# A change to a kernel

A Trainium2 kernel in raw Bass. Each change is traced through the code before it is run; then its result is given, and at the end why.

## The inputs

The reference program's inputs, by name, type and shape:

~~~text
x: float32 [128, 64, 384]
adj: float32 [128, 64, 64]
L0_gnn_Wl: float32 [2, 384, 384]
L0_gnn_bl: float32 [2, 384]
L0_gnn_Ws: float32 [2, 384, 384]
L0_gnn_bs: float32 [2, 384]
L0_gnn_Wr: float32 [2, 384, 384]
L0_gnn_br: float32 [2, 384]
L0_gnn_ln_w: float32 [2, 384]
L0_gnn_ln_b: float32 [2, 384]
L1_gnn_W_left: float32 [2, 384, 384]
L1_gnn_W_right: float32 [2, 384, 384]
L1_gnn_W_lin: float32 [2, 384, 384]
L1_gnn_b_lin: float32 [2, 384]
L1_gnn_ln_a: float32 [2, 384]
L1_gnn_ln_b: float32 [2, 384]
L2_gnn_Wq: float32 [384, 384]
L2_gnn_Wk: float32 [384, 384]
L2_gnn_Wv: float32 [384, 384]
L2_gnn_bv: float32 [384]
L2_gnn_Wo: float32 [384, 384]
L2_gnn_bo: float32 [384]
L3_gnn_Wq: float32 [384, 384]
L3_gnn_bq: float32 [384]
L3_gnn_Wk: float32 [384, 384]
L3_gnn_bk: float32 [384]
L3_gnn_Wv: float32 [384, 384]
L3_gnn_bv: float32 [384]
L3_gnn_beta: float32 []
~~~

## The kernel

This version passes the check below. Parts that the changes do not touch are left out, as marked.

~~~python
from contextlib import ExitStack
import concourse.bass as bass
from concourse import mybir
F32 = mybir.dt.float32
F32R = mybir.dt.float32r
ALU = mybir.AluOpType
ACT = mybir.ActivationFunctionType
AX = mybir.AxisListType
P = 128
S = 64
D = 384
KC = D // P
T = 4
R = T * P
GRAPHS = R // S
H = 12
HD = D // H
HP = P // HD
PAIRS = H // 2
Q = S // 2
DEN = D
DV = D + 1
RING = 4
# ... lines 24 to 26 left out
class Steps:
    def __init__(self, eng, sem, per_body):
        self.eng, self.sem, self.per_body = eng, sem, per_body
# ... lines 30 to 35 left out
    def after(self, ins):
        self.eng.wait_ge(self.sem, self.mark(ins))
# ... lines 38 to 41 left out
def split_weights(sh, eng, part, first, end):
    for k in range(first, end):
# ... lines 44 to 46 left out
        else:
            eng.wait_ge(sh.whi_done, k + 1)
            eng.tensor_tensor(sh.wlo[SLOT[k]][:, :, :], sh.stage[k % 2][:, :, :], sh.whi[SLOT[k]][:, :, :],
                              ALU.subtract).then_inc(sh.w_ready, 1)
# ... lines 51 to 54 left out
        sync.dma_start(sh.stage[k % 2][:, :, :], sh.w_dram[k]).then_inc(sh.w_in[k % 2], 16)
def rows_pass(nc, sh, groups, first_weight, x_in, x_out, adj_d, adjt_d, vec_d):
    iters = groups // 2
    nvec = 3
# ... lines 59 to 64 stand in the diff
        if i:
            return 0, 0
        return min(9 + 2 * s, 15), min(11 + 2 * s, 15)
    with ExitStack() as ctx:
        def sb(name, shape, dt=F32):
            return ctx.enter_context(nc.sbuf_tensor("l1_" + name, shape, dt))
# ... lines 71 to 79 stand in the diff
        dt_ = sb("dt", [P, T, S])
        craw = sb("craw", [P, T, DV])
        val = sb("val", [P, T, DV])
        adjt = [sb(f"adjt{a}", [P, T, S]) for a in "ab"]
        mask = [sb(f"mask{a}", [P, T, 2, 2, Q]) for a in "ab"]
        adjn = [sb(f"adjn{a}", [P, T, S]) for a in "ab"]
        sides = sb("sides", [P, KC, GRAPHS, 2, 2, Q])
        ut = sb("ut", [P, T, 2, 2, Q])
# ... lines 88 to 90 left out
        fstats = sb("fstats", [P, T, 6])
        faggr = sb("faggr", [P, T, 2])
        ring = [ctx.enter_context(nc.psum_tensor(f"l1_ring{k}", [P, 512], F32)) for k in range(RING)]
# ... lines 94 to 103 stand in the diff
        t_done = sem("t_done")
        ab_done = sem("ab_done")
        fb_done = sem("fb_done")
        f_done = sem("f_done")
        hi_done = sem("hi_done")
        lo_done = sem("lo_done")
        u_done = sem("u_done")
        mx_done = sem("mx_done")
        e_done = sem("e_done")
        ml_done = sem("ml_done")
        ml_evac = sem("ml_evac")
        v_done = sem("v_done")
        v_evac = sem("v_evac")
        d_done = sem("d_done")
# ... lines 118 to 129 left out
        dve_steps = sem("dve_steps")
        final_steps = sem("final_steps")
        pool_steps = sem("pool_steps")
# ... lines 133 to 141 stand in the diff
                    for tile, src in ((adjt[a], adjt_d), (adjn[a], adj_d)):
                        sync.dma_start(tile[S * b:S * b + S, :, :], src[l][b][g]).then_inc(adj_loaded[a], 16)
            def load_vectors(l):
# ... lines 145 to 159 stand in the diff
            for n in range(4 * iters):
# ... lines 161 to 171 stand in the diff
                    sync.wait_ge(d_done, n + 1)
                    load_adj(n + 2)
            store(groups - 1)
            for a in range(2):
# ... lines 176 to 188 stand in the diff
            def products(n, w):
                hi, lo = hhi[n % 2], hlo[n % 2]
                return [(hh, ww, c) for hh, ww in ((hi, sh.whi[w]), (hi, sh.wlo[w]), (lo, sh.whi[w])) for c in range(KC)]
            def values(n, w, ks):
                for k in ks:
                    pe.wait_ge(c_evac, T * n)
                    if k >= 2:
# ... lines 196 to 202 stand in the diff
                pe.wait_ge(hi_done, KC * (n + 1))
                for k in range(2 * KC):
                    w, m = SLOT[w0 + k // KC], k % KC
                    if k >= RING:
                        pe.wait_ge(ml_evac, 2 * KC * n + k - RING + 1)
                    elif k == 3:
                        pe.wait_ge(c_evac, T * n)
                    terms = products(n, w)
                    for j, (hh, ww, c) in enumerate(terms):
                        if k == 0 and hh is hlo[n % 2]:
                            pe.wait_ge(lo_done, KC * n + c + 1)
                        mm = nc.tensor.matmul(ring[k % RING][:, :], ww[:, c, m * P:(m + 1) * P], hh[:, c, :],
                                              start=(j == 0), stop=(j == len(terms) - 1))
                    mm.then_inc(ml_done, 1)
# ... lines 217 to 223 stand in the diff
                            for half in range(2):
# ... lines 225 to 238 stand in the diff
                            rows = slice(S * b, S * b + S)
                            mm = nc.tensor.matmul(context_banks[out][S * y:S * y + S, 0:DV], dt_[rows, t, :],
# ... lines 241 to 247 stand in the diff
                if s % 2 == 0:
# ... lines 249 to 267 stand in the diff
                    act.wait_ge(u_done, n)
                    nc.scalar.activation(sides[:, k % KC, :, :, 1 - k // KC, :],
                                         ring[k % RING][:, :].rearrange("p (g h i) -> p g h i", h=2, i=Q), ACT.Copy)\
                        .then_inc(ml_evac, 1)
            def context_out(n):
                for k, t in enumerate(context_order(n)):
# ... lines 274 to 286 stand in the diff
            steps = Steps(dve, dve_steps, 0)
            fsteps = Steps(dve, final_steps, 0)
            steps.begin(0)
            fsteps.begin(0)
            def high_parts(n):
# ... lines 292 to 303 stand in the diff
                dve.wait_ge(u_done, n + 1)
                dve.wait_ge(mask_done, n + 1)
                dve.wait_ge(e_done, n)
                steps.after(nc.vector.tensor_tensor(ut[:, :, :, :, :].rearrange("p t h w i -> p (t h w i)"), scores[:, :],
                                                    mask[a][:, :, :, :, :].rearrange("p t h w i -> p (t h w i)"), ALU.mult))
                nc.vector.tensor_tensor(ut[:, :, :, 0, :], ut[:, :, :, 0, :], ut[:, :, :, 1, :], ALU.add).then_inc(mx_done, 1)
            def deltas(n):
# ... lines 311 to 313 left out
                nc.vector.tensor_tensor(dt_[:, :, :], e[:, :, :], adjt[a][:, :, :], ALU.mult).then_inc(d_done, 1)
            def normalise(n):
# ... lines 316 to 326 left out
                nc.vector.tensor_scalar(VAR, VAR, float(D) / (D - 1), None, ALU.mult).then_inc(v_ready, 1)
                dve.wait_ge(pow_done, n + 1)
                steps.after(nc.vector.tensor_scalar(RSTD, RSTD, 1e-3, None, ALU.add))
                steps.after(nc.vector.reciprocal(RSTD, RSTD))
                steps.after(nc.vector.tensor_tensor(AA, RSTD, REC, ALU.mult))
                dve.wait_ge(z0_done, T * n)
                nc.vector.scalar_tensor_tensor(BB, aggr[:, :, 0], -1.0, AA, ALU.mult, ALU.mult).then_inc(ab_done, 1)
            def apply(n):
# ... lines 335 to 338 left out
                for t in range(T):
                    nc.vector.tensor_scalar(z[a][:, t, :], craw[:, t, 0:D], AA[:, t:t + 1], BB[:, t:t + 1],
                                            ALU.mult, ALU.add).then_inc(z0_done, 1)
# ... lines 342 to 348 stand in the diff
                    elif t < T - 1:
                        fsteps.after(ins)
                    else:
# ... lines 352 to 354 left out
                fsteps.after(ins)
            def final_stats(g):
                for t in range(T):
                    ins = nc.vector.bn_aggr(faggr[:, t, :], fstats[:, t, :])
                fsteps.after(ins)
                nc.vector.tensor_scalar(FV, faggr[:, :, 1], 1e-5, None, ALU.add).then_inc(fv_ready, 1)
            def final_apply(g, a):
                dve.wait_ge(fpow_done, g + 1)
                nc.vector.scalar_tensor_tensor(FB, faggr[:, :, 0], -1.0, FR, ALU.mult, ALU.mult).then_inc(fb_done, 1)
# ... lines 364 to 368 left out
            nc.vector.memset(scores[:, :], 0.0)
            nc.vector.memset(val[:, :, DEN:DEN + 1], 1.0).then_inc(cleared, 1)
# ... lines 371 to 373 left out
            for n in range(4 * iters):
# ... lines 375 to 379 left out
                for m, g, a in done:
                    final_sum(m, g, a)
                    final_stats(g)
# ... lines 383 to 391 stand in the diff
                normalise(n)
                apply(n)
            final_sum(4 * iters - 1, groups - 1, 1)
            final_stats(groups - 1)
            final_apply(groups - 1, 1)
        @block.gpsimd
        def _(pool):
            steps = Steps(pool, pool_steps, 0)
            steps.begin(0)
            def low_parts(n):
# ... lines 402 to 408 stand in the diff
                                               sh.tri[:, k:k + 1, :].rearrange("p k (h i) -> p k h i", h=2)
                                               .broadcast_to([P, T, 2, Q]), ALU.mult)
            def final_power(g):
# ... lines 412 to 414 left out
            def masks(n):
                a = n % 2
                pool.wait_ge(adj_loaded[a], 64 * (n // 2 + 1))
                pool.wait_ge(mx_done, max(n - 1, 0))
# ... lines 419 to 423 left out
            for n in range(4 * iters):
# ... lines 425 to 437 left out
                for t in range(T):
                    pool.wait_ge(z0_done, T * n + t + 1)
                    steps.after(nc.gpsimd.tensor_tensor(z[a][:, t, :], z[a][:, t, :], vec[:, l, GAIN, :], ALU.mult))
                    nc.gpsimd.tensor_tensor(z[a][:, t, :], z[a][:, t, :], vec[:, l, SHIFT, :], ALU.add).then_inc(z_done, 1)
            final_power(groups - 1)
def first_pass(nc, sh, groups, xt_in, x_in, x_out, adjt_d, vec_d, row_d, col_d):
    iters = groups // 2
    passes = 4 * iters
    RW = R + S
    NPROJ, NROW = 12, 8
    scale = float(D) ** -0.5
    def from_x(n):
        return n % 4 < 2
    def group(n):
        return 2 * (n // 4) + n % 2
# ... lines 453 to 456 left out
    with ExitStack() as ctx:
        tag = "l0_"
        def sb(name, shape, dt=F32):
            return ctx.enter_context(nc.sbuf_tensor(tag + name, shape, dt))
        def sem(name):
            return ctx.enter_context(nc.semaphore(tag + name))
        def bank(name):
            return ctx.enter_context(nc.psum_tensor(tag + name, [P, 512], F32))
        vec = sb("vec", [P, 2, 3, D])
# ... lines 466 to 469 left out
        zf = [sb(f"zf{a}", [P, T, D]) for a in "ab"]
        hf = sb("hf", [P, KC, RW])
        hhi = sb("hhi", [P, KC, RW], F32R)
        hlo = sb("hlo", [P, KC, RW], F32R)
# ... lines 474 to 476 left out
        val = sb("val", [P, GRAPHS, DV])
        vdiag = sb("vdiag", [P, T, DV])
        ediag = sb("ediag", [P, T, S])
        adjt = [sb(f"adjt{a}", [P, GRAPHS, S]) for a in "ab"]
        mask = [sb(f"mask{a}", [P, GRAPHS, S]) for a in "ab"]
        dmask = [sb(f"dmask{a}", [P, T, S]) for a in "ab"]
# ... lines 483 to 487 left out
        ring = [bank(f"ring{k}") for k in range(RING)]
        uu, et = bank("uu"), bank("et")
        cbank = [bank(f"ctx{k}") for k in range(2)]
# ... lines 491 to 495 left out
        x_loaded = sem("x_loaded")
        adj_loaded = [sem(f"adj_loaded{a}") for a in "ab"]
        stored = [sem(f"stored{a}") for a in "ab"]
        cleared = sem("cleared")
        t_done = sem("t_done")
        f_done = sem("f_done")
        hi_done = sem("hi_done")
        lo_done = sem("lo_done")
        u_done = sem("u_done")
        mx_done = sem("mx_done")
# ... lines 506 to 508 left out
        v_evac = sem("v_evac")
        vd_evac = sem("vd_evac")
        vd_done = sem("vd_done")
        d_done = sem("d_done")
# ... lines 513 to 530 left out
        def _(sync):
            def load_xt(g):
                sync.dma_start(hf[:, :, :], xt_in[g]).then_inc(xt_loaded, 16)
# ... lines 534 to 537 left out
            def load_x(g):
                sync.dma_start(x[:, :, :], x_in[g]).then_inc(x_loaded, 16)
            def load_vectors(l):
                for k in range(3):
                    sync.dma_start(vec[:, l, k, :], vec_d[l][k]).then_inc(vec_in[l], 16)
# ... lines 543 to 586 left out
        def _(pe):
            def scores(n):
# ... lines 589 to 593 left out
                for t in range(T):
                    for c in range(KC):
                        for b in range(2):
                            graph = slice((2 * t + b) * S, (2 * t + b + 1) * S)
                            mm = nc.tensor.matmul(uu[S * b:S * b + S, t * S:(t + 1) * S], hf[:, c, graph],
                                                  hf[:, c, graph], start=(c == 0), stop=(c == KC - 1))
                mm.then_inc(u_done, 1)
            def value(n, k):
# ... lines 602 to 605 left out
                for j, (hh, ww, c) in enumerate(terms):
# ... lines 607 to 610 left out
                    mm = nc.tensor.matmul(ring[k % RING][:, 0:D], hh[:, c, first:first + P], ww[:, c, :],
                                          start=(j == 0), stop=(j == len(terms) - 1))
                mm.then_inc(v_done, 1)
            def turn_rows(n, c, bank):
                pe.wait_ge(z0_done, T * (n - 1))
                for t in range(T):
                    mm = nc.tensor.transpose(bank[:, t * P:(t + 1) * P], zh[:, t, c * P:(c + 1) * P], sh.ident[:, :])
                mm.then_inc(t_done, 1)
            def turn_e(n):
                pe.wait_ge(e_done, n + 1)
                pe.wait_ge(d_done, n)
                for t in range(T):
                    mm = nc.tensor.transpose(et[:, t * P:(t + 1) * P], e[:, t, :, :].rearrange("p b j -> p (b j)"),
                                             sh.ident[:, :])
                mm.then_inc(et_done, 1)
            def context(n):
                pe.wait_ge(d_done, n + 1)
                pe.wait_ge(v_evac, NROW * (n + 1))
                for t in range(T):
                    pe.wait_ge(c_evac, max(T * n + t - 1, 0))
                    for b in range(2):
                        mm = nc.tensor.matmul(cbank[t % 2][S * b:S * b + S, 0:DV], dt_[:, 2 * t + b, :], val[:, 2 * t + b, :],
# ... lines 633 to 738 left out
        def _(dve):
            steps = Steps(dve, dve_steps, 0)
# ... lines 741 to 770 left out
            def values_out(n, ks):
                for k in ks:
# ... lines 773 to 775 left out
                    for b in range(2):
                        half = slice(S * b, S * b + S)
                        ins = nc.vector.tensor_tensor(val[half, (g + b) % GRAPHS, 0:D], ring[k % RING][half, 0:D],
# ... lines 779 to 791 left out
            def final_sum(g, half):
# ... lines 793 to 796 left out
                for t in (2 * half, 2 * half + 1):
                    ins = nc.vector.scalar_tensor_tensor(z[:, t, :], z[:, t, :], 0.0, x[:, t, :], ALU.max, ALU.add)
# ... lines 799 to 804 left out
            def final_variance(g):
# ... lines 806 to 810 left out
                nc.vector.tensor_scalar(FV, faggr[:, :, 1], 1e-5, None, ALU.add).then_inc(fv_ready, 1)
            def final_shift(g):
                dve.wait_ge(fpow_done, g + 1)
                nc.vector.scalar_tensor_tensor(FB, faggr[:, :, 0], -1.0, FR, ALU.mult, ALU.mult).then_inc(fb_done, 1)
            nc.vector.memset(vdiag[:, :, DEN:DEN + 1], 1.0)
            nc.vector.memset(val[:, :, DEN:DEN + 1], 1.0).then_inc(cleared, 1)
# ... lines 817 to 853 left out
        def _(pool):
            steps = Steps(pool, pool_steps, 0)
            steps.begin(0)
            def low_parts(n):
                for c in range(KC):
                    pool.wait_ge(hi_done, KC * n + c + 1)
                    nc.gpsimd.tensor_tensor(hlo[:, c, :], hf[:, c, :], hhi[:, c, :], ALU.subtract).then_inc(lo_done, 1)
            def masks(n):
                g, a = group(n), n % 2
                pool.wait_ge(adj_loaded[a], 32 * (g // 2 + 1))
                pool.wait_ge(d_done, max(n - 1, 0))
# ... lines 865 to 869 left out
                for b in range(2):
                    half = slice(S * b, S * b + S)
                    ins = nc.gpsimd.tensor_tensor(dmask[a][half, :, :], by_tile(adjt[a][half, :, :])[:, :, S * b:S * b + S],
# ... lines 873 to 880 left out
            def gain_shift(n):
# ... lines 882 to 886 left out
                for t in range(T):
                    pool.wait_ge(pool_steps, gained[t])
                    nc.gpsimd.tensor_tensor(z[:, t, :], z[:, t, :], rowvec[:, 1, :], ALU.add).then_inc(z_done, 1)
# ... lines 890 to 922 left out
def heads_pass(nc, sh, groups, x_ins, x_outs, adj_d, rowvec_d, colvec_d, beta_d):
    slots = 2 * groups
    scales = (float(D) ** -0.5, float(HD) ** -0.5)
    UNITS = KC * T // 2
    HO = HD + 1
    def project(n):
        return 0 <= n < groups
    def weight(n, k):
        return SLOT[(12 if project(n) else 16) + k]
    def weights_of_slot(n):
        return min(15 + 2 * n, 19), min(17 + 2 * n, 19)
    with ExitStack() as ctx:
        def sb(name, shape, dt=F32):
            return ctx.enter_context(nc.sbuf_tensor("h_" + name, shape, dt))
        def sem(name):
            return ctx.enter_context(nc.semaphore("h_" + name))
        def bank(name):
            return ctx.enter_context(nc.psum_tensor("h_" + name, [P, 512], F32))
# ... lines 941 to 943 left out
        x = [sb(f"x{a}", [P, T, D]) for a in "ab"]
        z = [sb(f"z{a}", [P, T, D]) for a in "ab"]
        hhi = sb("hhi", [P, KC, R], F32R)
        hlo = sb("hlo", [P, KC, R], F32R)
        q = sb("q", [P, KC, R])
        keys = sb("keys", [P, KC, GRAPHS, 2, S])
        halves = sb("halves", [P, 2])
# ... lines 951 to 961 stand in the diff
        aggr = sb("aggr", [P, T, 2])
        o = sb("o", [P, T, D])
        ohi = sb("ohi", [P, T, KC, P], F32R)
        olo = sb("olo", [P, T, KC, P], F32R)
        ring = [bank(f"ring{k}") for k in range(2)]
        scores = ctx.enter_context(nc.psum_tensor("h_scores", [P, HP, T, S], F32))
        pt = [bank(f"pt{k}") for k in range(2)]
        ot = [bank(f"ot{k}") for k in range(2)]
# ... lines 970 to 975 stand in the diff
        adj_loaded = [sem(f"adj_loaded{a}") for a in "ab"]
        stored = [sem(f"stored{a}") for a in "ab"]
        cleared = sem("cleared")
        t_done = sem("t_done")
        hi_done = sem("hi_done")
        lo_done = sem("lo_done")
# ... lines 982 to 984 left out
        v_evac = sem("v_evac")
        s_done = sem("s_done")
        s_evac = sem("s_evac")
        mx_done = sem("mx_done")
        sub_done = sem("sub_done")
        exp_done = sem("exp_done")
        pt_done = sem("pt_done")
# ... lines 992 to 996 left out
        olo_done = sem("olo_done")
        w_done = sem("w_done")
        w_evac = sem("w_evac")
# ... lines 1000 to 1007 left out
        def _(sync):
            def load_x(n, half):
                g, tiles = n % groups, slice(T // 2 * half, T // 2 * (half + 1))
                if not project(n):
                    sync.wait_ge(stored[g % 2], 16 * (g // 2 + 1))
                sync.dma_start(x[n % 2][:, tiles, :], x_ins[n // groups][g][:, tiles, :]).then_inc(x_loaded[n % 2], 16)
# ... lines 1014 to 1017 left out
            def store(n):
                sync.wait_ge(y_done, n + 1)
                sync.dma_start(x_outs[n // groups][n % groups], z[n % 2][:, :, :]).then_inc(stored[n % 2], 16)
# ... lines 1021 to 1032 left out
            for n in range(slots):
                if n:
                    if n + 1 < slots:
# ... lines 1036 to 1039 left out
                        sync.wait_ge(s_evac, UNITS * n)
# ... lines 1041 to 1043 left out
            for a in range(2):
                sync.wait_ge(stored[a], 16 * groups)
        @block.tensor
        def _(pe):
            def rows_turned(n, cs):
                pe.wait_ge(x_loaded[n % 2], 32 * (n // 2 + 1))
                for c in cs:
                    if project(n - 2):
                        pe.wait_ge(olo_done, T * (n - 2) + c + 1)
                    elif c < 2:
# ... lines 1054 to 1056 left out
                    for t in range(T):
                        mm = nc.tensor.transpose(row_banks[c][:, t * P:(t + 1) * P], x[n % 2][:, t, c * P:(c + 1) * P],
                                                 sh.ident[:, :])
                    mm.then_inc(t_done, 1)
            def query_key(n, k):
                w, m = weight(n, k % 2), k // 2
# ... lines 1063 to 1069 stand in the diff
                    if k == 0:
                        pe.wait_ge(lo_done, KC * n + c + 1)
                    for j, (ww, hh) in enumerate(((sh.whi[w], hhi), (sh.whi[w], hlo), (sh.wlo[w], hhi))):
                        mm = nc.tensor.matmul(ring[k % 2][:, :], ww[:, c, m * P:(m + 1) * P], hh[:, c, :],
                                              start=(c == 0 and j == 0), stop=(c == KC - 1 and j == 2))
                mm.then_inc(qk_done, 1)
            def row_major(hi, lo, w, out):
                terms = [(hh(c), ww[:, c, :]) for hh, ww in ((hi, sh.whi[w]), (hi, sh.wlo[w]), (lo, sh.whi[w]))
                         for c in range(KC)]
                for j, (lhs, rhs) in enumerate(terms):
                    mm = nc.tensor.matmul(out, lhs, rhs, start=(j == 0), stop=(j == len(terms) - 1))
                return mm
            def value(n, t):
                if t < 2:
                    pe.wait_ge(qk_evac, 2 * KC * n + 5 + t)
                else:
                    pe.wait_ge(v_evac, T * n + t - 1)
# ... lines 1087 to 1089 left out
            def chunk_scores(n, c):
                pe.wait_ge(qk_evac, 2 * KC * n + 2 * c + 2)
                pe.wait_ge(s_evac, UNITS * n + 2 * c)
                for t in range(T):
                    for b in range(2):
                        g, out = 2 * t + b, slice(S * b, S * b + S)
                        for r in range(2):
                            heads = slice(S * r, S * r + S)
                            mm = nc.tensor.matmul(scores[out, 2 * r:2 * r + 2, t, :], q[heads, c, g * S:(g + 1) * S],
                                                  keys[heads, c, g, :, :],
                                                  start=True, stop=True)
                mm.then_inc(s_done, 1)
            def probs_turned(n, t):
                prob = probs[n % 2]
                pe.wait_ge(exp_done, UNITS * n + 2 * KC - 1 + t // 2)
                for half in range(2):
                    if t:
                        pe.wait_ge(pt_evac, 2 * (T * n + t) - 1 + half)
                    elif n + 1 < slots:
                        pe.wait_ge(lo_done, KC * (n + 1) + half + 1)
                    else:
                        pe.wait_ge(pt_evac, 2 * T * n)
                    for j in range(PAIRS // 2):
                        m = PAIRS // 2 * half + j
                        mm = nc.tensor.transpose(pt[half][:, j * P:(j + 1) * P],
                                                 prob[:, m // 2, t, m % 2 * 2:m % 2 * 2 + 2, :].rearrange("p h j -> p (h j)"),
                                                 sh.ident[:, :])
                    mm.then_inc(pt_done, 1)
            def output(n, t):
                pe.wait_ge(pt_evac, 2 * (T * n + t + 1))
                pe.wait_ge(v_evac, T * n + t + 1)
                pe.wait_ge(n_done, max(T * n + t - 1, 0))
# ... lines 1122 to 1128 stand in the diff
                        mm = nc.tensor.matmul(ot[t % 2][rows, 2 * m * HO:2 * (m + 1) * HO], probt[t % 2][:, m, rows],
                                              val[:, 2 * t + b, m, :, :].rearrange("p h f -> p (h f)"),
                                              start=True, stop=True)
                mm.then_inc(o_done, 1)
            def outputs_turned(n, ts):
                for t in ts:
                    pe.wait_ge(n_done, T * n + t + 1)
                    pe.wait_ge(pt_evac, 2 * T * (n + 1))
                    for c in range(KC):
                        mm = nc.tensor.transpose(output_banks[t][:, c * P:(c + 1) * P], o[:, t, c * P:(c + 1) * P],
                                                 sh.ident[:, :])
                    mm.then_inc(ot_done, 1)
            def result(n, t):
# ... lines 1142 to 1150 stand in the diff
            for k in range(2 * KC):
                query_key(0, k)
            chunk_scores(0, 0)
# ... lines 1154 to 1196 left out
        def _(act):
            def high_parts(n):
                for c in range(KC):
                    act.wait_ge(t_done, KC * n + c + 1)
                    act.wait_ge(v_done, T * n)
                    nc.scalar.activation(hhi[:, c, :], row_banks[c][:, :], ACT.Copy).then_inc(hi_done, 1)
            def query_key(n, k):
# ... lines 1204 to 1206 left out
                if k % 2 == 0:
                    if project(n):
                        ins = nc.scalar.activation(q[:, c, :], ring[0][:, :], ACT.Copy)
                    else:
                        ins = nc.scalar.activation(q[:, c, :], ring[0][:, :], ACT.Identity, bias=colvec[:, 0, c:c + 1])
                else:
                    for h in range(2):
                        ins = nc.scalar.activation(keys[:, c, :, h, :], ring[1][:, :].rearrange("p (g j) -> p g j", j=S),
                                                   ACT.Identity, scale=halves[:, h:h + 1],
                                                   bias=keycol[:, n // groups, h, c:c + 1])
                ins.then_inc(qk_evac, 1)
# ... lines 1218 to 1225 stand in the diff
                    act.wait_ge(w_done, T * n)
                    nc.scalar.activation(ohi[:, t, :, :].rearrange("p c j -> p (c j)"), output_banks[t][:, 0:D], ACT.Copy)\
                        .then_inc(ohi_done, 1)
            def probs_out(n, t):
                act.wait_ge(o_done, max(T * n + t - 1, 0))
                for half in range(2):
                    act.wait_ge(pt_done, 2 * (T * n + t) + half + 1)
                    nc.scalar.activation(probt[t % 2][:, PAIRS // 2 * half:PAIRS // 2 * (half + 1), :]
                                         .rearrange("p m i -> p (m i)"), pt[half][:, 0:PAIRS // 2 * P], ACT.Copy)\
# ... lines 1235 to 1281 left out
        def _(dve):
            steps = Steps(dve, dve_steps, 0)
            steps.begin(0)
            def low_parts(n):
                for c in range(KC):
                    dve.wait_ge(hi_done, KC * n + c + 1)
                    nc.vector.tensor_tensor(hlo[:, c, :], row_banks[c][:, :], hhi[:, c, :], ALU.subtract).then_inc(lo_done, 1)
            def maxima(n, k):
# ... lines 1290 to 1309 stand in the diff
                bank = ring[t % 2]
                dve.wait_ge(v_done, T * n + t + 1)
                dve.wait_ge(o_done, max(T * (n - 1) + t + 1, 0))
                src = bank[:, 0:D].rearrange("p (m q f) -> p m q f", q=2, f=HD)
                for b in range(2):
                    rows = slice(S * b, S * b + S)
                    for p in range(2):
                        ins = nc.vector.tensor_tensor(val[S * p:S * p + S, 2 * t + b, :, p, 0:HD], src[rows, :, p, :],
                                                      bias[rows, :, p, :], ALU.add)
                ins.then_inc(v_evac, 1)
            def additive_mask(n):
                dve.wait_ge(adj_loaded[n % 2], 32 * (n // 2 + 1))
                if not project(n):
                    m = adjp[n % 2][:, :, :]
                    ins = nc.vector.tensor_scalar(off, m, 0.0, 1.0, ALU.is_gt, ALU.subtract)
                    steps.after(ins)
                    steps.after(nc.vector.tensor_scalar(m, m, beta[:, 0:1], None, ALU.mult))
                    steps.after(nc.vector.scalar_tensor_tensor(m, off, 9e15, m, ALU.mult, ALU.add))
            def divide(n, t):
                out = ot[t % 2][:, 0:H * HO].rearrange("p (h f) -> p h f", f=HO)
# ... lines 1330 to 1333 left out
                else:
                    dve.wait_ge(stored[n % 2], 16 * (n // 2))
                    dst = z[n % 2][:, t, :]
# ... lines 1337 to 1343 stand in the diff
                for t in ts:
                    dve.wait_ge(ohi_done, T * n + t + 1)
                    nc.vector.tensor_tensor(olo[:, t, :, :].rearrange("p c j -> p (c j)"), output_banks[t][:, 0:D],
                                            ohi[:, t, :, :].rearrange("p c j -> p (c j)"), ALU.subtract).then_inc(olo_done, 1)
# ... lines 1348 to 1354 stand in the diff
                    dve.wait_ge(w_evac, T * (n + 1))
                else:
                    dve.wait_ge(x_used, 2 * n + 2)
                for t in range(T):
                    ins = nc.vector.bn_stats(stats[:, t, :], z[n % 2][:, t, :])
                steps.after(ins)
                for t in range(T):
                    ins = nc.vector.bn_aggr(aggr[:, t, :], stats[:, t, :])
                steps.after(ins)
                dve.wait_ge(y_done, n)
                nc.vector.tensor_scalar(FV, aggr[:, :, 1], 1e-5, None, ALU.add).then_inc(fv_ready, 1)
            def final_shift(n):
                dve.wait_ge(fpow_done, n + 1)
                nc.vector.scalar_tensor_tensor(FB, aggr[:, :, 0], -1.0, FR, ALU.mult, ALU.mult).then_inc(fb_done, 1)
            nc.vector.memset(halves[:, :], 0.0)
            nc.vector.memset(keycol[:, :, :, :], 0.0)
            nc.vector.memset(val[:, :, :, :, :], 0.0).then_inc(cleared, 1)
# ... lines 1372 to 1429 left out
            final_shift(slots - 1)
        @block.gpsimd
        def _(pool):
# ... lines 1433 to 1442 stand in the diff
                    if project(n):
                        pool.wait_ge(stored[n % 2], 16 * (n // 2))
                        ins = nc.gpsimd.tensor_tensor(z[n % 2][:, t, :], x[n % 2][:, t, :], rowvec[:, 1, :], ALU.add)
                    else:
                        pool.wait_ge(n_done, T * n + t + 1)
                        ins = nc.gpsimd.tensor_tensor(z[n % 2][:, t, :], z[n % 2][:, t, :], x[n % 2][:, t, :], ALU.add)
# ... lines 1449 to 1477 left out
def shared(nc, ctx, early, weights, consts):
    sh = Shared()
    def sb(name, shape, dt=F32):
        return ctx.enter_context(nc.sbuf_tensor(name, shape, dt))
    def sem(name):
        return ctx.enter_context(nc.semaphore(name))
# ... lines 1484 to 1499 left out
    with nc.Block() as block:
        @block.sync
        def _(sync):
            for dst, src in zip((sh.ident, sh.tri, sh.sides, sh.power), consts):
                sync.dma_start(dst[:], src).then_inc(sh.const_in, 16)
# ... lines 1505 to 1509 left out
    half = np.arange(P) // S
# ... lines 1511 to 1514 left out
def build(nc, a):
    groups = a["x"].shape[0] // GRAPHS
# ... lines 1517 to 1571 left out
~~~

## The check

Each version is built for the chip and then run in the instruction-level simulator with its race detector on. The run must end, and the outputs must be finite and agree with the reference within bounds. A version can fail by a data race, a semaphore race, a deadlock, NaN or inf, wrong values, a read of memory that it has not written, or a refusal by the build. The simulator fills memory that was never written with NaN and refuses most reads of bytes that still belong to an earlier tile. The race detector takes semaphore waits and drains, with what follows from them, as order. Queue order serves between TensorE's matmuls and transposes, except in the row-tile case below; on another engine it does not order a compute instruction's write after an earlier compute instruction's read, whatever the distance. It also counts as data races, when nothing orders them, two engines on one PSUM bank and 32-partition quadrant, reads included; two matmuls from different row tiles of one tiling mode into one bank and quadrant; and two Pool instructions in which different Q7 cores both read or both write the same 16 partitions, the cores being counted from each operand's start partition. A wait on an engine's compute instruction covers its earlier compute instructions. Most reads of SBUF or PSUM bytes last written under another tensor's name are refused, padding included.

## Change 1, to the kernel above

~~~diff
--- before.py
+++ after.py
@@ -59,6 +59,10 @@
     GAIN, SHIFT = 1, 2
     NPROJ = NROW = 4
     scale = float(D) ** -0.5
+    def from_x(n):
+        return n % 4 < 2
+    def group(n):
+        return 2 * (n // 4) + n % 2
     def context_order(n):
         return (0, 1, 2, 3) if n % 4 < 2 else (0, 2, 1, 3)
     def weights_of_slot(i, s):
@@ -71,9 +75,9 @@
         def sem(name):
             return ctx.enter_context(nc.semaphore("l1_" + name))
         vec = sb("vec", [P, 2, nvec, D])
-        x = [sb(f"x{a}", [P, T, D]) for a in "ab"]
+        x = [sb(f"x{a}", [P, T, D]) for a in "abc"]
         z = [sb(f"z{a}", [P, T, D]) for a in "ab"]
-        hf = sb("hf", [P, KC, R])
+        hf = [sb(f"hf{a}", [P, KC, R]) for a in "ab"]
         hhi = [sb(f"hhi{a}", [P, KC, R], F32R) for a in "ab"]
         hlo = [sb(f"hlo{a}", [P, KC, R], F32R) for a in "ab"]
         e = sb("e", [P, T, S])
@@ -94,10 +98,12 @@
         scores = ctx.enter_context(nc.psum_tensor("l1_scores", [P, 512], F32))
         cbank = [ctx.enter_context(nc.psum_tensor(f"l1_ctx{k}", [P, 512], F32)) for k in range(3)]
         context_banks = (*cbank, ring[3])
+        def value_bank(n, k):
+            return cbank[2] if k == 3 and from_x(n) else cbank[k % 2]
         DENS, REC, VAR, RSTD, AA, BB = (small[:, k, :] for k in range(6))
         FV, FR, FB = (small[:, k, :] for k in range(6, 9))
         vec_in = [sem(f"vec_in{l}") for l in range(2)]
-        x_loaded = [sem(f"x_loaded{a}") for a in "ab"]
+        x_loaded = [sem(f"x_loaded{a}") for a in "abc"]
         adj_loaded = [sem(f"adj_loaded{a}") for a in "ab"]
         stored = [sem(f"stored{a}") for a in "ab"]
         cleared = sem("cleared")
@@ -133,9 +139,9 @@
         block = ctx.enter_context(nc.Block())
         @block.sync
         def _(sync):
-            def load_x(a, g, half):
+            def load_x(g, half):
                 tiles = slice(T // 2 * half, T // 2 * (half + 1))
-                sync.dma_start(x[a][:, tiles, :], x_in[g][:, tiles, :]).then_inc(x_loaded[a], 16)
+                sync.dma_start(x[g % 3][:, tiles, :], x_in[g][:, tiles, :]).then_inc(x_loaded[g % 3], 16)
             def load_adj(n):
                 g, l, a = 2 * (n // 4) + n % 2, n % 4 // 2, n % 2
                 for b in range(2):
@@ -145,15 +151,17 @@
                 for k in range(nvec):
                     sync.dma_start(vec[:, l, k, :], vec_d[l][k]).then_inc(vec_in[l], 16)
             for half in range(2):
-                load_x(0, 0, half)
+                load_x(0, half)
             load_adj(0)
             load_weights(sh, sync, 9, 11)
             load_vectors(0)
             for half in range(2):
-                load_x(1, 1, half)
+                load_x(1, half)
             load_adj(1)
             load_vectors(1)
             load_weights(sh, sync, 11, 15)
+            for half in range(2):
+                load_x(2, half)
             def store(g):
                 sync.wait_ge(y_done, g + 1)
                 sync.dma_start(x_out[g], z[g % 2][:, :, :]).then_inc(stored[g % 2], 16)
@@ -161,11 +169,11 @@
                 i, s = n // 4, n % 4
                 done = [2 * i] if s == 3 else [2 * i - 1] if s == 0 and i else []
                 for g in done:
-                    if g + 2 < groups:
+                    if g + 3 < groups:
                         sync.wait_ge(x_half, g + 1)
-                        load_x(g % 2, g + 2, 0)
+                        load_x(g + 3, 0)
                         sync.wait_ge(x_used, g + 1)
-                        load_x(g % 2, g + 2, 1)
+                        load_x(g + 3, 1)
                     store(g)
                 if n + 2 < 4 * iters:
                     sync.wait_ge(mask_done, n + 1)
@@ -176,13 +184,17 @@
                 sync.wait_ge(stored[a], 16 * iters)
         @block.tensor
         def _(pe):
-            def transposes(n, a, src_x, i):
-                if src_x:
-                    pe.wait_ge(x_loaded[a], 32 * (i + 1))
+            def transposes(n):
+                g = group(n)
+                if from_x(n):
+                    pe.wait_ge(x_loaded[g % 3], 32 * (g // 3 + 1))
+                    src = x[g % 3]
                 else:
                     pe.wait_ge(z_done, T * (n - 1))
-                src = x[a] if src_x else z[a]
+                    src = z[n % 2]
                 for c in range(KC):
+                    if n:
+                        pe.wait_ge(ml_evac, 2 * KC * (n - 1) + (5, 6, 3)[c])
                     for t in range(T):
                         mm = nc.tensor.transpose(ring[c][:, t * P:(t + 1) * P], src[:, t, c * P:(c + 1) * P], sh.ident[:, :])
                     mm.then_inc(t_done, 1)
@@ -196,7 +208,7 @@
                         pe.wait_ge(v_evac, NROW * n + k - 1)
                     terms = products(n, w)
                     for j, (hh, ww, c) in enumerate(terms):
-                        mm = nc.tensor.matmul(cbank[k % 2][:, 0:D], hh[:, c, k * P:(k + 1) * P], ww[:, c, :],
+                        mm = nc.tensor.matmul(value_bank(n, k)[:, 0:D], hh[:, c, k * P:(k + 1) * P], ww[:, c, :],
                                               start=(j == 0), stop=(j == len(terms) - 1))
                     mm.then_inc(v_done, 1)
             def projections(n, w0):
@@ -217,7 +229,7 @@
             def pair_scores(n):
                 pe.wait_ge(cleared, 1)
                 pe.wait_ge(ml_evac, 2 * KC * (n + 1))
-                pe.wait_ge(d_done, n)
+                pe.wait_ge(mx_done, n)
                 for t in range(T):
                     for c in range(KC):
                         for b in range(2):
@@ -225,14 +237,14 @@
                                 g, first = 2 * t + b, S * b + Q * half
                                 mm = nc.tensor.matmul(
                                     scores[first:first + Q, t * P + Q * half:t * P + Q * half + 3 * Q],
-                                    hf[:, c, g * S + Q * half:g * S + Q * half + Q],
+                                    hf[n % 2][:, c, g * S + Q * half:g * S + Q * half + Q],
                                     sides[:, c, g, :, :, :].rearrange("p h w i -> p (h w i)")[:, Q * half:Q * half + 3 * Q],
                                     start=(c == 0), stop=(c == KC - 1))
                 mm.then_inc(u_done, 1)
             def context(n):
                 pe.wait_ge(d_done, n + 1)
-                pe.wait_ge(v_evac, NROW * (n + 1))
                 for p in range(2):
+                    pe.wait_ge(v_evac, NROW * n + 3 + p)
                     for y in range(2):
                         for b in range(2):
                             t, out = (2 * y + p, 2 * p + b) if n % 4 < 2 else (2 * p + y, 2 * b + p)
@@ -241,7 +253,7 @@
                                                   val[rows, t, :], start=True, stop=True)
                     mm.then_inc(c_done, 1)
             pe.wait_ge(sh.const_in, sh.const_count)
-            transposes(0, 0, True, 0)
+            transposes(0)
             for n in range(4 * iters):
                 i, s, last = n // 4, n % 4, n + 1 == 4 * iters
                 w0 = first_weight + 3 * (s // 2)
@@ -249,19 +261,20 @@
                     pe.wait_ge(sh.w_ready, w0 + 3)
                 projections(n, w0)
                 values(n, SLOT[w0 + 2], range(0, 2))
+                if not last:
+                    transposes(n + 1)
                 pair_scores(n)
-                if not last:
-                    transposes(n + 1, (n + 1) % 2, s in (0, 3), i + (s == 3))
                 values(n, SLOT[w0 + 2], range(2, 4))
                 context(n)
         @block.scalar
         def _(act):
-            def chunks(n, from_x):
+            def chunks(n):
                 for c in range(KC):
                     act.wait_ge(t_done, KC * n + c + 1)
-                    act.wait_ge(u_done, n)
-                    act.wait_ge(lo_done, max(KC * (n - 1) + c + 1, 0))
-                    nc.scalar.activation(hf[:, c, :], ring[c][:, :], ACT.Copy if from_x else ACT.Relu).then_inc(f_done, 1)
+                    act.wait_ge(u_done, max(n - 1, 0))
+                    act.wait_ge(lo_done, max(KC * (n - 2) + c + 1, 0))
+                    nc.scalar.activation(hf[n % 2][:, c, :], ring[c][:, :], ACT.Copy if from_x(n) else ACT.Relu)\
+                        .then_inc(f_done, 1)
             def projections_out(n):
                 for k in range(2 * KC):
                     act.wait_ge(ml_done, 2 * KC * n + k + 1)
@@ -274,13 +287,13 @@
                     act.wait_ge(c_done, 2 * n + k // 2 + 1)
                     act.wait_ge(z0_done, T * n)
                     nc.scalar.activation(craw[:, t, :], context_banks[t][:, 0:DV], ACT.Copy).then_inc(c_evac, 1)
-            chunks(0, True)
+            chunks(0)
             for n in range(4 * iters):
                 projections_out(n)
+                if n + 1 < 4 * iters:
+                    chunks(n + 1)
                 act.wait_ge(mx_done, n + 1)
                 nc.scalar.activation(e[:, :, :].rearrange("p t (h i) -> p t h i", h=2), ut[:, :, :, 0, :], ACT.Exp, scale=scale).then_inc(e_done, 1)
-                if n + 1 < 4 * iters:
-                    chunks(n + 1, n % 4 in (0, 3))
                 context_out(n)
         @block.vector
         def _(dve):
@@ -292,12 +305,12 @@
                 for c in range(KC):
                     dve.wait_ge(f_done, KC * n + c + 1)
                     dve.wait_ge(v_done, max(NPROJ * (n - 1), 0))
-                    nc.vector.tensor_copy(hhi[n % 2][:, c, :], hf[:, c, :]).then_inc(hi_done, 1)
+                    nc.vector.tensor_copy(hhi[n % 2][:, c, :], hf[n % 2][:, c, :]).then_inc(hi_done, 1)
             def values_out(n, l, ks):
                 for k in ks:
                     dve.wait_ge(v_done, NPROJ * n + k + 1)
                     dve.wait_ge(c_done, 2 * n)
-                    nc.vector.tensor_tensor(val[:, k, 0:D], cbank[k % 2][:, 0:D], vec[:, l, 0, :], ALU.add)\
+                    nc.vector.tensor_tensor(val[:, k, 0:D], value_bank(n, k)[:, 0:D], vec[:, l, 0, :], ALU.add)\
                         .then_inc(v_evac, 1)
             def one_side(n):
                 i, a = n // 4, n % 2
@@ -342,7 +355,7 @@
             def final_sum(n, g, a):
                 for t in range(T):
                     dve.wait_ge(z_done, T * n + t + 1)
-                    ins = nc.vector.scalar_tensor_tensor(z[a][:, t, :], z[a][:, t, :], 0.0, x[a][:, t, :], ALU.max, ALU.add)
+                    ins = nc.vector.scalar_tensor_tensor(z[a][:, t, :], z[a][:, t, :], 0.0, x[g % 3][:, t, :], ALU.max, ALU.add)
                     if t == T // 2 - 1:
                         ins.then_inc(x_half, 1)
                         dve.wait_ge(x_half, g + 1)
@@ -383,9 +396,9 @@
                 values_out(n, l, range(0, 2))
                 for m, g, a in done:
                     final_apply(g, a)
-                one_side(n)
                 if n + 1 < 4 * iters:
                     high_parts(n + 1)
+                one_side(n)
                 values_out(n, l, [2])
                 deltas(n)
                 values_out(n, l, [3])
@@ -402,7 +415,7 @@
                 for c in range(KC):
                     pool.wait_ge(hi_done, KC * n + c + 1)
                     pool.wait_ge(v_done, max(NPROJ * (n - 1), 0))
-                    nc.gpsimd.tensor_tensor(hlo[n % 2][:, c, :], hf[:, c, :], hhi[n % 2][:, c, :], ALU.subtract)\
+                    nc.gpsimd.tensor_tensor(hlo[n % 2][:, c, :], hf[n % 2][:, c, :], hhi[n % 2][:, c, :], ALU.subtract)\
                         .then_inc(lo_done, 1)
             def side(out, adjacency, k):
                 return nc.gpsimd.tensor_tensor(out, adjacency[:, :, :].rearrange("p t (h i) -> p t h i", h=2),
@@ -951,11 +964,12 @@
         keycol = sb("keycol", [P, 2, 2, KC])
         val = sb("val", [P, GRAPHS, PAIRS, 2, HO])
         probs = [sb(f"prob{a}", [P, KC, T, HP, S]) for a in "ab"]
+        logits = sb("logits", [P, KC, HP, T, S])
         probt = [sb(f"probt{k}", [P, PAIRS, P]) for k in range(2)]
         adjp = [sb(f"adjp{a}", [P, T, S]) for a in "ab"]
         off = sh.stage[1][:, 0, 0:T * S].rearrange("p (t j) -> p t j", t=T)
-        mx = sb("mx", [P, KC, T, HP])
-        amx = [sb(f"amx{a}", [P, KC, T, HP]) for a in "ab"]
+        mx = sb("mx", [P, KC, HP, T])
+        amx = [sb(f"amx{a}", [P, KC, HP, T]) for a in "ab"]
         rec = sb("rec", [P, T, H])
         small = sb("small", [P, 3, T])
         stats = sb("stats", [P, T, 6])
@@ -970,6 +984,7 @@
         FV, FR, FB = (small[:, k, :] for k in range(3))
         row_banks = (pt[0], pt[1], ot[0])
         output_banks = (pt[0], pt[1], ot[0], ot[1])
+        result_banks = (ring[0], ring[1], ot[1], ring[0])
         vec_in = sem("vec_in")
         col_in = sem("col_in")
         x_loaded = [sem(f"x_loaded{a}") for a in "ab"]
@@ -1063,7 +1078,7 @@
                 if k >= 2:
                     pe.wait_ge(qk_evac, 2 * KC * n + k - 1)
                 elif project(n - 2):
-                    pe.wait_ge(w_evac, T * (n - 2) + 3 + k)
+                    pe.wait_ge(w_evac, T * (n - 2) + (4, 2)[k])
                 else:
                     pe.wait_ge(v_evac, max(T * (n - 1) + 3 + k, 0))
                 for c in range(KC):
@@ -1122,7 +1137,7 @@
                 if t == 0 and n + 1 < slots:
                     pe.wait_ge(lo_done, KC * (n + 2))
                 if t == 1 and project(n - 1):
-                    pe.wait_ge(olo_done, T * n)
+                    pe.wait_ge(w_evac, T * (n - 1) + 3)
                 for m in range(PAIRS):
                     for b in range(2):
                         rows = slice(S * b, S * b + S)
@@ -1142,9 +1157,11 @@
                 pe.wait_ge(olo_done, T * n + t + 1)
                 if t < 2:
                     pe.wait_ge(v_evac, T * (n + 1) + 3 + t)
+                elif t == 2:
+                    pe.wait_ge(olo_done, T * (n + 1))
                 else:
-                    pe.wait_ge(w_evac, T * n + t - 1)
-                row_major(lambda c: ohi[:, t, c, :], lambda c: olo[:, t, c, :], weight(n, 3), ring[t % 2][:, 0:D])\
+                    pe.wait_ge(w_evac, T * n + 1)
+                row_major(lambda c: ohi[:, t, c, :], lambda c: olo[:, t, c, :], weight(n, 3), result_banks[t][:, 0:D])\
                     .then_inc(w_done, 1)
             pe.wait_ge(sh.w_ready, 15)
             rows_turned(0, range(KC))
@@ -1218,8 +1235,10 @@
             def exponential(n, k):
                 c, u = k // 2, k % 2
                 act.wait_ge(sub_done, UNITS * n + k + 1)
-                e = probs[n % 2][:, c, 2 * u:2 * u + 2, :, :].rearrange("p t h j -> p (t h j)")
-                nc.scalar.activation(e, e, ACT.Exp).then_inc(exp_done, 1)
+                act.wait_ge(pt_done, max(2 * T * (n - 1), 0))
+                ts = slice(2 * u, 2 * u + 2)
+                nc.scalar.activation(probs[n % 2][:, c, ts, :, :].rearrange("p t h j -> p h t j"), logits[:, c, :, ts, :],
+                                     ACT.Exp).then_inc(exp_done, 1)
             def outputs_high(n, ts):
                 for t in ts:
                     act.wait_ge(ot_done, T * n + t + 1)
@@ -1290,20 +1309,17 @@
                 c, u = k // 2, k % 2
                 ts = slice(2 * u, 2 * u + 2)
                 dve.wait_ge(s_done, KC * n + c + 1)
-                dve.wait_ge(pt_done, max(2 * T * (n - 1), 0))
-                dve.wait_ge(sub_done, max(UNITS * (n - 1) + k + 1, 0))
-                prob = probs[n % 2]
-                row = prob[:, c, ts, :, :].rearrange("p t h j -> p (t h) j")
-                for t in range(2):
-                    ins = nc.vector.scalar_tensor_tensor(
-                        prob[:, c, 2 * u + t, :, :], scores[:, :, 2 * u + t, :], scales[n // groups],
-                        adjp[n % 2][:, 2 * u + t:2 * u + t + 1, :].broadcast_to([P, HP, S]), ALU.mult, ALU.add)
-                ins.then_inc(s_evac, 1)
+                dve.wait_ge(exp_done, max(UNITS * (n - 1) + k + 1, 0))
+                row = logits[:, c, :, ts, :]
+                nc.vector.scalar_tensor_tensor(
+                    row.rearrange("p h t j -> p h (t j)"), scores[:, :, ts, :].rearrange("p h t j -> p h (t j)"),
+                    scales[n // groups], adjp[n % 2][:, ts, :].rearrange("p t j -> p (t j)").unsqueeze(1)
+                    .broadcast_to([P, HP, 2 * S]), ALU.mult, ALU.add).then_inc(s_evac, 1)
                 dve.wait_ge(s_evac, UNITS * n + k + 1)
                 if project(n):
-                    nc.vector.tensor_reduce(amx[n % 2][:, c, ts, :].rearrange("p t h -> p (t h)"), row, AX.X, ALU.max,
+                    nc.vector.tensor_reduce(amx[n % 2][:, c, :, ts], row, AX.X, ALU.max,
                                             apply_absolute_value=True)
-                nc.vector.tensor_reduce(mx[:, c, ts, :].rearrange("p t h -> p (t h)"), row, AX.X, ALU.max)\
+                nc.vector.tensor_reduce(mx[:, c, :, ts], row, AX.X, ALU.max)\
                     .then_inc(mx_done, 1)
             def values_out(n, t):
                 bias = rowvec[:, 2 * (n // groups), :].rearrange("p (m q f) -> p m q f", q=2, f=HD)
@@ -1337,7 +1353,7 @@
                 steps.after(nc.vector.reciprocal(rec[:, t, :], out[:, :, HD]))
                 if project(n):
                     recs = rec[:, t, :].rearrange("p (c h) -> p c h", c=KC)
-                    steps.after(nc.vector.scalar_tensor_tensor(recs, amx[n % 2][:, :, t, :], 0.0, recs, ALU.is_gt, ALU.mult))
+                    steps.after(nc.vector.scalar_tensor_tensor(recs, amx[n % 2][:, :, :, t], 0.0, recs, ALU.is_gt, ALU.mult))
                 nc.vector.tensor_tensor(dst.rearrange("p (h f) -> p h f", f=HD), out[:, :, 0:HD],
                                         rec[:, t, :].unsqueeze(2).broadcast_to([P, H, HD]), ALU.mult).then_inc(n_done, 1)
             def outputs_low(n, ts):
@@ -1348,7 +1364,7 @@
             def result_out(n, t):
                 dve.wait_ge(x_used, 2 * n + 2)
                 dve.wait_ge(w_done, T * n + t + 1)
-                nc.vector.tensor_tensor(z[n % 2][:, t, :], ring[t % 2][:, 0:D], z[n % 2][:, t, :], ALU.add)\
+                nc.vector.tensor_tensor(z[n % 2][:, t, :], result_banks[t][:, 0:D], z[n % 2][:, t, :], ALU.add)\
                     .then_inc(w_evac, 1)
             def final_stats(n):
                 if project(n):
@@ -1433,10 +1449,10 @@
             def take_off(n, k):
                 c, u = k // 2, k % 2
                 ts = slice(2 * u, 2 * u + 2)
-                row = probs[n % 2][:, c, ts, :, :].rearrange("p t h j -> p (t h) j")
+                row = logits[:, c, :, ts, :]
                 pool.wait_ge(mx_done, UNITS * n + k + 1)
-                nc.gpsimd.tensor_tensor(row, row, mx[:, c, ts, :].rearrange("p t h -> p (t h)").unsqueeze(2)
-                                        .broadcast_to([P, 2 * HP, S]), ALU.subtract).then_inc(sub_done, 1)
+                nc.gpsimd.tensor_tensor(row, row, mx[:, c, :, ts].unsqueeze(3).broadcast_to([P, HP, 2, S]),
+                                        ALU.subtract).then_inc(sub_done, 1)
             def residual(n, ts):
                 pool.wait_ge(x_loaded[n % 2], 32 * (n // 2 + 1))
                 for t in ts:
~~~

### Trace

1. Hunks in order.
 - `from_x` and `group` are added to `rows_pass`.
 - `x` becomes three buffers and `hf` two.
 - `value_bank` sends k=3 of an x pass to `cbank[2]`; `x_loaded` gets three semaphores.
 - `load_x` uses slot `g % 3`, loads group 2 at the start and g+3 later.
 - `transposes(n)` waits per ring bank and moves before `pair_scores`, which now waits on `mx_done`.
 - `context` waits on `v_evac` per p.
 - `chunks(n+1)` moves before the Exp; `high_parts(n+1)` moves before `one_side(n)`; `hf` reads are indexed by n%2.
 - `heads_pass`: new `logits`, `mx`/`amx` as [KC, HP, T], `result_banks`, and changed waits in `query_key`, `output`, `result`, `exponential`, `maxima`, `take_off`, `divide`.

2. Ring banks. Projections use `ring[k % RING]`, k=0..5, so banks 0,1,2,3,0,1. The last evacuation is count 5 for bank 0, 6 for bank 1 and 3 for bank 2. The new wait `2 * KC * (n - 1) + (5, 6, 3)[c]` for pass n matches: transposes(1) waits for 5, 6, 3 and transposes(5) for 29, 30, 27. Projections(n+1) then overwrite these banks behind `hi_done, KC * (n + 2)`, which follows `f_done`, the ACT read of each bank. No open access remains here.

3. Double `hf`. Chunks(n) writes `hf[n%2]`, last read by pass n-2: pair_scores(n-2) brings `u_done` to n-1, which is the wait; low_parts(n-2) is covered by `KC * (n - 2) + c + 1`, and high_parts(n-2) precedes those via `hi_done`. For n=2 the values are 1 and c+1. Correct.

4. Can the reordered rows pass lock? PE in pass n does projections, values 0-1, transposes(n+1), pair_scores, values 2-3, context. Transposes(n+1) need `z_done` T*n, hence pass n-1, or an x load, and per ring bank the `ml_evac` counts of projections_out(n). ACT does projections_out(n), chunks(n+1), then Exp(n). DVE does values_out 0-1, final_apply, high_parts(n+1), one_side(n). High parts need chunks, which need transposes, which need neither scores(n) nor one_side(n). No cycle appears in the printed lines; Pool's body order is left out, but its new input `hi_done` only arrives earlier.

5. x loads. Groups 0, 1, 2 take slots 0, 1, 2 with the wait `32 * (g // 3 + 1)`. Group 3 is loaded at sync n=3 after `x_half` 1 and `x_used` 1, that is after group 0's final sum. It is needed by transposes(5), in PE pass 4. Group 4 is loaded at sync n=4 and needed by transposes(8), in pass 7; group 5 at n=7, needed in pass 8. In time each time. The start load of group 2 requires groups ≥ 3; `build` has `groups = a["x"].shape[0] // GRAPHS`, which is 128 // 8 = 16.

6. Values and context banks. For an x pass, k=0,1,2,3 go to cbank 0,1,0,2. `cbank[2]` was last context output 2 of pass n-1, evacuated by `c_evac, T * n`. Context p=0 writes outputs 0 and 1 and reads val 0 and 2 after `v_evac` 4n+3: k=0..2 are out, so both hold. p=1 writes cbank[2] and ring[3] after 4n+4. For a z pass, p=0 reads val 0, 1 and writes banks 0, 2; k=3 sits in bank 1 and may still be read by DVE, a different bank. p=1 writes 1, 3 after 4n+4. Row tiles differ by b and go to separate banks (out=b or 2b+p), so the different-row-tile collision of the Trainium skill's PSUM page does not arise.

7. `pair_scores` with `mx_done, n`. Scores are read only by the first one_side op, which `steps.after` completes before the op that raises `mx_done`. `e` and `dt_` keep their own waits: Exp(n) follows one_side(n), which DVE issues after deltas(n-1); values_out(n) waits `c_done, 2 * n` before dt_ changes. Closed.

8. `logits` hazards. maxima(n,k) writes `logits[:, c, :, ts, :]` after `exp_done` 6(n-1)+k+1, the last reader of that region; Pool's read of `mx` precedes it through `sub_done`. Exp now writes `probs[n % 2]` after `pt_done` 8(n-1), the transposes of n-2. take_off waits on `mx_done`, which follows both reductions. First use: maxima writes every byte before it is read. Is the single buffer a lock? exp(n-1,k) depends on sub_done and pt_done of n-2; the slot loop on ACT is left out, and no printed line puts it behind maxima(n).

9. Shapes. `row` is [128,4,2,64]; merging t and j is contiguous (64 within 128), and so it is in `scores`. `adjp` broadcasts to [128,4,128]. The reductions give [128,4,2], matching `amx[:, c, :, ts]`. Exp's output, "p t h j -> p h t j", equals its input shape. Pool's subtract has three free dimensions, as `side` has. `amx[:, :, :, t]` is [128,3,4], matching `recs`. Legal: Pool touches only SBUF here.

10. `result_banks`. t=0,1 wait for value(n+1) t=2,3 out of ring 0,1. t=2 takes ot[1] after `olo_done` T*(n+1), its last reader (output_banks[3]). t=3 takes ring[0] after w_evac 4n+1, result 0 out. query_key k=0 then waits 4 (t=3), k=1 waits 2 (t=1). Right.

11. Does `output(n,1)` risk a lock on `w_evac, T * (n - 1) + 3`? That count is result 2 of n-1 leaving ot[1]. Output(n,0) already waits for `lo_done` of n+1, whose high parts need value(n) complete, so results(n-1) have their inputs by then. Whether they are issued before output(n,1) lies in the omitted slot loop. ot[0] is guarded by rows_turned(n+1), which waits on `olo_done` for its bank 2.

12. Space. Rows grow by 12 KiB, heads by 12 KiB plus nothing for mx; the shared total cannot be formed from the printed lines.

13. No printed line shows a fault. The riskiest new access is result t=2 into ot[1], closed by `olo_done, T * (n + 1)` before it and the w_evac wait of output(n+1,1) after it; the omitted loop order and the space total are the residual risks. The forecast is a pass.

Verdict before the run: it passes the check (chance of passing: 75 in 100).

### Result

The version passed the check. It also gave the right result on a Trainium2 chip.

## Why change 1 passed

A near version failed with a data race:

~~~text
PsumBankConflict: PSUM bank conflict (core 0): DVE READ(l1_ctx1) and the earlier PE WRITE(l1_ctx1) both use PSUM bank 6, partitions 0-31, and nothing orders them: the earlier instruction is PE instruction #4964 and engine DVE is only synchronized with PE instructions through #4962.
Prior Instruction I-11797 :  PE Matmult out=[dt.float32@l1_ctx1_set:[[512, 64], [1, 385]]] in=[dt.float32@l1_val_set+98560:[[1540, 64], [1, 385]], dt.float32@l1_dt_set+16384:[[256, 64], [1, 64]]] start_tensor_calc=True stop_tensor_calc=True tile_size=(64, 64) tile_position=(64, 0) 
[cut]
~~~

From that version to this one:

~~~diff
--- before.py
+++ after.py
@@ -99,4 +99,6 @@
         cbank = [ctx.enter_context(nc.psum_tensor(f"l1_ctx{k}", [P, 512], F32)) for k in range(3)]
         context_banks = (*cbank, ring[3])
+        def value_bank(n, k):
+            return cbank[2] if k == 3 and from_x(n) else cbank[k % 2]
         DENS, REC, VAR, RSTD, AA, BB = (small[:, k, :] for k in range(6))
         FV, FR, FB = (small[:, k, :] for k in range(6, 9))
@@ -207,5 +209,5 @@
                     terms = products(n, w)
                     for j, (hh, ww, c) in enumerate(terms):
-                        mm = nc.tensor.matmul(cbank[k % 2][:, 0:D], hh[:, c, k * P:(k + 1) * P], ww[:, c, :],
+                        mm = nc.tensor.matmul(value_bank(n, k)[:, 0:D], hh[:, c, k * P:(k + 1) * P], ww[:, c, :],
                                               start=(j == 0), stop=(j == len(terms) - 1))
                     mm.then_inc(v_done, 1)
@@ -309,5 +311,5 @@
                     dve.wait_ge(v_done, NPROJ * n + k + 1)
                     dve.wait_ge(c_done, 2 * n)
-                    nc.vector.tensor_tensor(val[:, k, 0:D], cbank[k % 2][:, 0:D], vec[:, l, 0, :], ALU.add)\
+                    nc.vector.tensor_tensor(val[:, k, 0:D], value_bank(n, k)[:, 0:D], vec[:, l, 0, :], ALU.add)\
                         .then_inc(v_evac, 1)
             def one_side(n):
~~~

The place that could most easily break is `context(n)`, which now starts its first half after `pe.wait_ge(v_evac, NROW * n + 3 + p)`. At p=0 that is 4n+3, so only values k=0..2 are out, while DVE still has `values_out(n, l, [3])` to do after `deltas(n)`.

In an x pass, p=0 writes outputs 0 and 1. `value_bank` puts k=3 in `cbank[2]`, which context writes only at p=1, after 4n+4. In a z pass, k=3 stays in `cbank[1]`; p=0 writes banks 0 and 2, and p=1 writes banks 1 and 3. The values read also fit: val 0 and 2, or 0 and 1, at p=0.

The near version used `cbank[k % 2]`, so k=3 sat in `cbank[1]` in every pass. Its message names a DVE read of `l1_ctx1` and PE #4964, a 64 by 64 matmul at tile position (64, 0). That fits b=1, y=0, p=0 of an x pass, where out=1. The DVE read is likely `values_out` of k=3. DVE knew PE only through #4962.

The deciding rule, no two engines unordered on one bank and quadrant, is in the message; the Trainium skill's PSUM page says the chip raises a collision there. The kernel before the change waited for `NROW * (n + 1)` and was safe. The near version on a chip: not run.

The trace in hindsight. The forecast was right. Step 6 decided it: it places k=3 and checks both halves in both pass kinds.

Step 1, "changed waits in": the hunks of `take_off` and `divide` change only operands, and their waits stay as they were.

Step 6, "(out=b or 2b+p)": in an x pass out is 2p+b, so p=1 gives 2 and 3; the banks still differ by b.

Step 8, "pt_done of n-2": exp(n-1) waits for 8(n-2), the transposes through n-3.

Step 11, "have their inputs by then": `value(n)` complete does not show this by itself; the `lo_done` wait does, since DVE issues low_parts(n+1) after outputs_low(n-1), which brings `olo_done` to the 4n that result 2 of n-1 needs.

Step 13, "The riskiest new access is result t=2": the near version's run shows the context write into the value bank is one that really breaks.

Steps 4, 8, 11 and 12 left loop order or space to unprinted lines; the pass settles those doubts for the tested sizes.

To carry over. When one wait for all evacuations is split into a wait per half, list for each half the PSUM banks it writes and the bank of every value not yet evacuated, in each pass kind.
